# A change to a kernel

A Trainium2 kernel in raw Bass. Each change is traced through the code before it is run; then its result is given, and at the end why.

## The inputs

From the reference program:

~~~python
kernel_name = 'mk_early_fusion_embed_d1_tok_img512_r4_985651'
~~~

The reference program's inputs, by name, type and shape:

~~~text
x: float32 [4, 512, 64, 2]
x_txt: int32 [4, 77]
mask_BS_f1_0: float32 [4, 77]
L0_tok_w1: float32 [64, 8]
L0_tok_w2: float32 [64, 8]
L0_tok_w3: float32 [64, 64]
L0_tok_w4: float32 [64, 8]
L0_tok_w5: float32 [64, 8]
L0_tok_w6: float32 [64, 64]
L0_tok_w7: float32 [64, 8]
L0_tok_w8: float32 [64, 8]
L0_tok_w9: float32 [64, 64]
L0_tok_w10: float32 [64, 8]
L0_tok_w11: float32 [64, 8]
L0_tok_w12: float32 [64, 64]
L0_tok_alpha: float32 [1]
L0_tok_gamma: float32 [1]
L0_txt_item_emb: float32 [100001, 128]
L0_txt_pos_emb: float32 [200, 128]
L0_txt_Wq: float32 [4, 128, 128]
L0_txt_bq: float32 [4, 128]
L0_txt_Wk: float32 [4, 128, 128]
L0_txt_bk: float32 [4, 128]
L0_txt_Wv: float32 [4, 128, 128]
L0_txt_bv: float32 [4, 128]
L0_txt_Wo: float32 [4, 128, 128]
L0_txt_bo: float32 [4, 128]
L0_txt_ln1_g: float32 [4, 128]
L0_txt_ln1_b: float32 [4, 128]
L0_txt_ln2_g: float32 [4, 128]
L0_txt_ln2_b: float32 [4, 128]
L0_txt_W1: float32 [4, 128, 512]
L0_txt_b1: float32 [4, 512]
L0_txt_W2: float32 [4, 512, 128]
L0_txt_b2: float32 [4, 128]
L0_txt_lnf_g: float32 [128]
L0_txt_lnf_b: float32 [128]
L0_attn_W_q: float32 [128, 128]
L0_attn_W_k: float32 [128, 128]
L0_attn_W_v: float32 [512, 128]
L0_attn_W_out: float32 [128, 512]
L0_ffn_ln_g: float32 [128]
L0_ffn_ln_b: float32 [128]
L0_ffn_Wq: float32 [128, 128]
L0_ffn_Wk: float32 [128, 128]
L0_ffn_Wv: float32 [128, 128]
L0_ffn_Wo: float32 [128, 128]
L0_ffn_qn_g: float32 [64]
L0_ffn_kn_g: float32 [64]
L0_ffn_gate_W: float32 [128, 8]
L0_ffn_gate_b: float32 [8]
L0_ffn_W1: float32 [8, 128, 512]
L0_ffn_b1: float32 [8, 512]
L0_ffn_W2: float32 [8, 512, 128]
L0_ffn_b2: float32 [8, 128]
~~~

## The kernel

This version passes the check below. Parts that the changes do not touch are left out, as marked.

~~~python
from contextlib import ExitStack
import concourse.bass as bass
from concourse import mybir
F32 = mybir.dt.float32
F32R = mybir.dt.float32r
BF16 = mybir.dt.bfloat16
I32 = mybir.dt.int32
U32 = mybir.dt.uint32
ALU = mybir.AluOpType
ACT = mybir.ActivationFunctionType
AX = mybir.AxisListType
P = 128
BATCH, TOK, CH = 4, 512, 64
TXT = 77
D = 2 * CH
TT = TOK // P
TILES = TT + 1
T = TOK + TXT
ROWS = [P] * TT + [TXT]
NEG = -1.0e30
DQ = CH // 8
UNITS = 4 * TT
LAYERS, HEADS, HD, FF = 4, 8, 16, 512
SEQ4 = BATCH * TXT
KT = FF // P
LH, LD, LV = 8, 16, 64
# ... lines 27 to 32 left out
TILES_ALL = BATCH * TILES
# ... lines 34 to 43 left out
def fusion_kernel(nc, A, out):
    ctx = ExitStack()
    with ctx:
# ... lines 47 to 50 left out
        TP = TILES * P
# ... lines 52 to 62 left out
        ident = sb("ident", [P, P])
# ... lines 64 to 67 left out
        hmask = sb("hmask", [P, HEADS])
# ... lines 69 to 77 left out
        rs_l = sb("rs_l", [P, TILES_ALL])
        nb_l = sb("nb_l", [P, TILES_ALL])
# ... lines 80 to 88 left out
        sT = sb("sT", [P, 2, TP])
# ... lines 90 to 93 left out
        ones = sb("ones", [P, T])
# ... lines 95 to 124 left out
        xT = sb1("xT", [P, TOK])
        qT = sb1("qT", [P, TOK], F32R)
        kT = sb1("kT", [P, TOK], F32R)
        v_tok = sb1("v_tok", [P, TT, 4 * CH])
        prob = sb1("prob", [P, 2, TOK])
        probT = sb1("probT", [P, 2, TOK])
# ... lines 131 to 167 left out
        gact = sb1("gact", [P, KT, SEQ4])
        w1_raw = sb1("w1_raw", [P, 2, EF])
        first_half.close()
        y_all = sb("y_all", [P, POS])
        y_h = sb("y_h", [P, POS], F32R)
        y_l = sb("y_l", [P, POS], F32R)
        linear_part = ExitStack()
        def sb2(name, shape, dt=F32):
# ... lines 176 to 188 stand in the diff
        lsbd = sb2("lsbd", [P, 2, LH * LV])
        linear_part.close()
        w2_h = sb("w2_h", [P, E * EK, D], F32R)
        w2_l = sb("w2_l", [P, E * EK, D], F32R)
        attention_part = ExitStack()
        def sb3(name, shape, dt=F32):
            return attention_part.enter_context(nc.sbuf_tensor(name, shape, dt))
        CHUNKS = [(0, 3), (3, TILES)]
        BANK_LQ, BANK_LTXT, BANK_LK, BANK_LV = 0, 1, 2, 3
        COL_LK, COL_LQ = P, 2 * P
# ... lines 199 to 204 left out
        fq = sb3("fq", [P, 2, FH, T])
        fk = sb3("fk", [P, 2, T])
        fp = sb3("fp", [P, 2, T])
        fpn = sb3("fpn", [P, 2, T])
# ... lines 209 to 212 left out
        foT = sb3("foT", [P, 2, T])
        attention_part.close()
        hid = sb("hid", [P, 4, TOK])
        hid_h = sb("hid_h", [P, 2, EK, TOK], F32R)
        hid_l = sb("hid_l", [P, 2, EK, TOK], F32R)
        gated = sb("gated", [P, 2, TOK])
        acc = sb("acc", [P, TOK])
# ... lines 220 to 223 left out
        ps = ctx.enter_context(nc.psum_tensor("ps", [P, 8, 512], F32))
        psf = ps[:, :, :].rearrange("p b n -> p (b n)")
        def banks(first, width, rows_=P):
            return psf[0:rows_, first * 512:first * 512 + width]
        S = {}
        for n in ("""const_pool x_loaded qk_weights qk_repeated qk_high params txt_ids txt_embed params_later setup_psum setup_done
# ... lines 230 to 236 left out
                  stat_tok rstd_lin stat_h rstd_h
                  la_norm la_normT la_hT la_qk la_min la_exp la_feat la_vfull la_vdone la_qz la_den la_rden la_rT la_q
                  la_ktps la_ktok la_qbd la_at la_masked la_ot la_lo la_state la_sbd la_y seq_tile lin_free
# ... lines 240 to 259 left out
        def nth(turn, per_turn, k):
            return turn * per_turn + k
        def add_bias(pool, rows_, l):
            pool.tensor_tensor(tx_res[:, :, :], tx[:, :, :],
                               rows_[:, bass.ds(l, 1), :].broadcast_to([TXT, BATCH, D]), ALU.add).then_inc(S["tx_resid"], 1)
        @block.sync
        def _(sp):
# ... lines 267 to 278 left out
            def param(dst, src):
                sp.dma_start(dst, src).then_inc(S["params"], 16)
# ... lines 281 to 288 left out
            def later(dst, src):
                sp.dma_start(dst, src).then_inc(S["params_later"], 16)
# ... lines 291 to 295 left out
            def layer_weights(l, first=False):
                for dst, src, loaded, used, per in (
# ... lines 298 to 309 left out
                    sp.dma_start(dst, s).then_inc(S[loaded], 16)
# ... lines 311 to 321 left out
            def load(signal, dst, src):
                sp.dma_start(dst, src).then_inc(S[signal], 16)
# ... lines 324 to 349 left out
            def spread_gates(c, first=False):
                for e in range(E):
                    if not first:
                        sp.wait_ge(S["acc_used"], nth(c, E, e + 1 - E))
                    sp.dma_start(gate_b[:, e, :], gimg_rows[e:e + 1, bass.ds(c * TOK, TOK)].partition_broadcast(P)).then_inc(gate_in[e], 16)
            def store_chunk(b):
                sp.wait_ge(S["chunk_done"], nth(b, 1, 1))
                sp.dma_start(out[bass.ds(b, 1), 0:TOK, :].rearrange("a (t p) c -> p (a t) c", p=P), seq[:, bass.ds(b * TILES, TT), :]).then_inc(S["stored"], 16)
# ... lines 358 to 366 left out
            for b, r0, tile_, p0, n in TXT_PIECES:
                sp.dma_start(out[b, TOK + r0:TOK + r0 + n, :], txt_acc[p0:p0 + n, tile_, :]).then_inc(S["stored"], 16)
            sp.wait_ge(S["stored"], 16 * (BATCH + len(TXT_PIECES)))
        @block.gpsimd
        def _(pool):
# ... lines 372 to 402 left out
            pool.memset(ones[:, :], 1.0)
            pool.memset(causal01[:, :], 1.0)
            pool.memset(sT[:, :, :], 0.0)
# ... lines 406 to 414 left out
            pool.affine_select(out=hmask[:, :], in_=hmask[:, :], compare_op=ALU.is_ge, fill=0.0,
                               base=0, pattern=[[-HD, HEADS]], channel_multiplier=1)
            pool.drain()
            pool.affine_select(out=hmask[:, :], in_=hmask[:, :], compare_op=ALU.is_gt, fill=0.0,
                               base=HD, pattern=[[HD, HEADS]], channel_multiplier=-1)
            pool.drain().then_inc(S["const_pool"], 1)
            def rstd_txt(turn, k):
                pool.wait_ge(S["tx_stat"], nth(turn, 2, k))
                pool.tensor_tensor(tx_ve[:, :], tx_mv[:, :, 1], eps[0:TXT, 0:BATCH], ALU.add)
                pool.drain()
                pool.tensor_tensor(tx_rs[:, :], tx_ve[:, :], neghalf[0:TXT, 0:BATCH], ALU.pow).then_inc(S["tx_rstd"], 1)
            def deviations(tiles, n):
                pool.tensor_tensor(va_l[:, tiles], mv_l[:, tiles, 1], eps[:, 0:n], ALU.add)
                pool.tensor_tensor(nb_l[:, tiles], mv_l[:, tiles, 0], minus[:, 0:n], ALU.mult)
                pool.drain()
                pool.tensor_tensor(rs_l[:, tiles], va_l[:, tiles], neghalf[:, 0:n], ALU.pow)
                pool.drain()
                pool.tensor_tensor(nb_l[:, tiles], nb_l[:, tiles], rs_l[:, tiles], ALU.mult).then_inc(S["rstd_lin"], 1)
# ... lines 433 to 442 left out
                pool.wait_ge(S["stat_tok"], nth(l, 1, 1))
                tiles = bass.ds(l * TILES, TT)
                deviations(tiles, TT)
                rstd_txt(l, 3)
            pool.wait_ge(S["stat_tok"], BATCH + 1)
            deviations(slice(TT, TILES_ALL, TILES), BATCH)
            with pool.Fori(0, PAIRS) as p:
# ... lines 450 to 458 stand in the diff
                pool.wait_ge(S["stat_h"], nth(p, 1, 1))
                tiles = bass.ds(p * 2 * TILES, 2 * TILES)
                pool.tensor_tensor(va_f[:, tiles], mv_f[:, tiles, 1], eps[:, 0:2 * TILES], ALU.add)
                pool.drain()
                pool.tensor_tensor(rs_f[:, tiles], va_f[:, tiles], neghalf[:, 0:2 * TILES], ALU.pow)
                pool.drain()
                pool.tensor_tensor(vb_f[:, tiles], rs_f[:, tiles], rs_f[:, tiles], ALU.mult)
                pool.drain()
                pool.tensor_tensor(vb_f[:, tiles], vb_f[:, tiles], mv_f[:, tiles, 1], ALU.mult)
                pool.drain()
                pool.tensor_tensor(vb_f[:, tiles], vb_f[:, tiles], eps[:, 0:2 * TILES], ALU.add)
# ... lines 470 to 472 left out
                pool.tensor_tensor(rs_f[:, tiles], rs_f[:, tiles], va_f[:, tiles], ALU.mult)
                pool.tensor_tensor(nb_f[:, tiles], mv_f[:, tiles, 0], minus[:, 0:2 * TILES], ALU.mult)
                pool.drain()
                pool.tensor_tensor(nb_f[:, tiles], nb_f[:, tiles], rs_f[:, tiles], ALU.mult).then_inc(S["rstd_h"], 1)
            pool.wait_ge(S["block_params"], 16 * (6 + E))
            with pool.Fori(0, PAIRS) as p:
                for g, (t0, t1) in enumerate(CHUNKS):
                    for s in range(2):
                        pool.wait_ge(S["fa_ss"], nth(p, 2 * TILES, 2 * (t1 - 1) + s + 1))
                        pool.tensor_tensor(ss[:, s, t0:t1, :], ss[:, s, t0:t1, :], tiny[:, 0:4 * (t1 - t0)].rearrange("p (t h) -> p t h", h=4), ALU.add)
# ... lines 483 to 488 left out
                for s in range(2):
                    pool.wait_ge(S["y_high"], nth(p, 2, s + 1))
                    for cols in (bass.ds((2 * p + s) * TOK, TOK), bass.ds(BATCH * TOK + (2 * p + s) * TXT, TXT)):
                        op = pool.tensor_tensor(y_l[:, cols], y_all[:, cols], y_h[:, cols].bitcast(F32), ALU.subtract)
                    op.then_inc(S["y_split"], 1)
        @block.tensor
        def _(pe):
            def transpose(dst, src, rows_in):
                return pe.transpose(dst, src, ident[0:rows_in, 0:rows_in])
# ... lines 498 to 502 left out
            def tok_project_qk(b):
                pe.wait_ge(S["xT_ready"], nth(b, 1, 1))
                for k, bank in enumerate((BANK_Q, BANK_K)):
                    pe.matmul(ps[:, bank, :], w_qk[:, k, :, :].rearrange("p a r -> p (a r)"), xT[:, :], start=True, stop=True).then_inc(S["proj_full"], 1)
# ... lines 507 to 670 left out
            def turn_tiles(s, tiles):
                for i in tiles:
                    r = ROWS[i]
                    c0 = 4 * s * 512 + i * P
                    mm = transpose(psf[:, c0:c0 + r], xn[0:r, s, i, :], r)
                return mm
            BO, BS, BA = 0, 2, 4
            PAIR_ROWS = P // 4
            def la_scores(p, s, i):
                r = ROWS[i]
# ... lines 681 to 683 left out
                for g in range(4):
                    rows_ = slice(g * PAIR_ROWS, (g + 1) * PAIR_ROWS)
                    mm = pe.matmul(ps[0:r, BA + g, 0:2 * r], lk[rows_, s, i * P:i * P + r],
                                   lqbd[rows_, s, :, 0:r], start=True, stop=True)
                mm.then_inc(S["la_at"], 1)
            def la_outputs(p, s, i):
                r = ROWS[i]
                bank = BO + s
                if i >= 1:
                    pe.wait_ge(S["la_sbd"], nth(p, 2 * TT, 2 * (i - 1) + s + 1))
                    pe.wait_ge(S["seq_tile"], nth(p, 2 * TILES, 2 * (i - 1) + s + 1))
                    for g in range(4):
                        pe.matmul(ps[:, bank, g * r:(g + 1) * r], lsbd[:, s, g * P:(g + 1) * P], lq[:, s, i * P:i * P + r],
                                  start=(g == 0), stop=False, skip_group_check=True)
                pe.wait_ge(S["la_masked"], nth(p, 2 * TILES, 2 * i + s + 1))
                for h in range(LH):
                    p0, g = LV * (h % 2), h // 2
                    mm = pe.matmul(ps[p0:p0 + LV, bank, g * r:(g + 1) * r], lv[0:r, s, i, h * LV:(h + 1) * LV],
                                   la[0:r, s, h, 0:r], start=(i == 0 and h < 2), stop=True, skip_group_check=True)
                mm.then_inc(S["la_ot"], 1)
            def la_state(p, s, i):
                if i >= 1:
                    pe.wait_ge(S["la_sbd"], nth(p, 2 * TT, 2 * (i - 1) + s + 1))
                for g in range(4):
                    rows_ = slice(g * PAIR_ROWS, (g + 1) * PAIR_ROWS)
                    mm = pe.matmul(ps[rows_, BS + s, 0:2 * LV], lktok[:, s, i, rows_], lv[:, s, i, 2 * g * LV:2 * (g + 1) * LV],
                                   start=(i == 0), stop=(i == TT - 1), skip_group_check=True)
                mm.then_inc(S["la_state"], 1)
            def la_project(p, s, i):
                r = ROWS[i]
# ... lines 714 to 718 left out
            with pe.Fori(0, PAIRS) as p:
                for s in range(2):
                    pe.wait_ge(S["lin_free"], nth(p, 2, s + 1))
                    pe.wait_ge(S["la_norm"], nth(p, 4, s + 1))
                    turn_tiles(s, range(TT)).then_inc(S["la_normT"], 1)
                w_query, w_key = w_lT[:, 0:P], w_lT[:, P:2 * P]
                for s in range(2):
# ... lines 726 to 765 stand in the diff
                        for s in range(2):
                            la_project(p, s, i - 1)
                    la_scores(p, 1, i)
                    for s in range(2):
                        la_outputs(p, s, i)
                        if i < TT:
                            la_state(p, s, i)
# ... lines 773 to 777 left out
            def fa_scores(p, n):
                i, h, s = units[n]
                r, width = ROWS[i], min((i + 1) * P, T)
# ... lines 781 to 787 left out
                c0 = 4 * s * 512 + i * P
                pe.matmul(psf[0:r, c0:c0 + r], identb[0:r, 0:r], causalb[0:r, 0:r],
# ... lines 790 to 792 left out
            def fa_turn(p, n):
                i, h, s = units[n]
                r = ROWS[i]
# ... lines 796 to 798 left out
                for j in range(i + 1):
                    c = ROWS[j]
                    mm = transpose(ps[0:c, 4 * s + 2, j * r:(j + 1) * r], fpn[0:r, s, j * P:j * P + c], r)
                mm.then_inc(S["fa_pt"], 1)
            def fa_values(p, n):
                i, h, s = units[n]
                r = ROWS[i]
# ... lines 806 to 809 left out
                for j in range(i + 1):
                    c = ROWS[j]
# ... lines 812 to 815 left out
            with pe.Fori(0, PAIRS) as p:
                for s in range(2):
                    pe.wait_ge(S["y_done"], nth(p, 2, s + 1))
                    pe.wait_ge(S["fa_xn"], nth(p, 2, s + 1))
                    turn_tiles(s, range(TILES)).then_inc(S["fa_xT"], 1)
# ... lines 821 to 828 left out
                for g, (t0, t1) in enumerate(CHUNKS):
                    for s in range(2):
                        pe.wait_ge(S["fa_norm"], nth(p, 4, 2 * g + s + 1))
                        for part in range(2):
                            for i in range(t0, t1):
                                r = ROWS[i]
                                c0 = (4 * s + 2 * part) * 512 + i * P
# ... lines 836 to 900 left out
        def _(dve):
# ... lines 902 to 909 left out
            def tok_queries_keys(b):
                for k, (dst, high, bank, ready) in enumerate(((qT, q_high, BANK_Q, "q_ready"), (kT, k_high, BANK_K, "k_ready"))):
                    dve.wait_ge(S["qk_high"], nth(b, 2, k + 1))
                    dve.scalar_tensor_tensor(dst[:, :], high[:, :].bitcast(F32), low_rows[:, k:k + 1], ps[:, bank, :],
                                             ALU.mult, ALU.add).then_inc(S[ready], 1)
# ... lines 915 to 920 left out
            def tok_out(b, n):
# ... lines 922 to 925 left out
                if a % 2 == 0:
                    dve.tensor_scalar(intra[:, s, :], o, rsum[:, n:n + 1], mix[:, s:s + 1], ALU.mult, ALU.mult).then_inc(S["out_done"], 1)
                else:
                    dst = seq[:, bass.ds(b * TILES + i, 1), s * CH:(s + 1) * CH]
                    dve.scalar_tensor_tensor(dst, o.unsqueeze(1), rsum[:, n:n + 1], intra[:, s, :].unsqueeze(1), ALU.mult, ALU.add).then_inc(S["out_done"], 1)
# ... lines 931 to 942 left out
            def scale_turned(l, k, g, c):
                dve.wait_ge(S["tx_normT"], nth(l, 2, k))
                dve.tensor_scalar(hT[:, :], ps[:, BANK_TX, 0:SEQ4], vcol[:, bass.ds(VEC[g] + l, 1)], vcol[:, bass.ds(VEC[c] + l, 1)],
                                  ALU.mult, ALU.add).then_inc(S["tx_hT"], 1)
            def txt_kbd(l, b):
                dve.scalar_tensor_tensor(
# ... lines 949 to 951 left out
                    hmask[:, :].unsqueeze(2).broadcast_to([P, HEADS, TXT]), ALU.add, ALU.mult).then_inc(S["tx_kbd"], 1)
# ... lines 953 to 959 left out
            def txt_shift(l, b):
# ... lines 961 to 964 left out
                dve.tensor_tensor(ts[:, b, :].rearrange("p (g h t) -> p g h t", g=2, h=HEADS // 2), scores,
                                  tnm[:, b, :].rearrange("p (g h) -> p g h", g=2).unsqueeze(3).broadcast_to([TXT, 2, HEADS // 2, TXT]),
                                  ALU.add).then_inc(S["tx_shift"], 1)
            def txt_context(l, b):
# ... lines 969 to 972 left out
                dve.tensor_tensor(tctx[:, b, :].rearrange("p (h d) -> p h d", h=HEADS), o[:, :, 0:HD],
                                  trs[:, b, :].unsqueeze(2).broadcast_to([TXT, HEADS, HD]), ALU.mult).then_inc(S["tx_ctx"], 1)
# ... lines 975 to 1029 left out
            dve.tensor_reduce(low_rows[:, :], low_sel[:, :, :], AX.X, ALU.add)
            dve.wait_ge(S["qk_weights"], 16 * 12)
            for part in range(3):
                cols = slice(part * DQ, (part + 1) * DQ)
                dve.tensor_scalar(w_qk[:, 0, :, cols], w_qk_in[:, 0, :, :], DQ ** -0.5, None, ALU.mult)
                dve.tensor_copy(w_qk[:, 1, :, cols], w_qk_in[:, 1, :, :])
# ... lines 1036 to 1039 left out
            dve.tensor_reduce(hpair[:, :], hmask[:, :].rearrange("p (g j) -> p j g", j=2), AX.X, ALU.add)
            dve.wait_ge(S["setup_psum"], 1)
            dve.tensor_copy(vcol[:, :], ps[:, 7, 0:NVEC[0]])
            dve.tensor_scalar(padrow[:, :, :], padrow[:, :, :], 0.0, NEG, ALU.is_equal, ALU.mult)
            dve.drain()
            dve.tensor_tensor(tmask[:, :, :], padrow[:, :, :], causal_t[:, :].unsqueeze(1).broadcast_to([TXT, BATCH, TXT]), ALU.add)
            dve.tensor_scalar(bq4[:, :], vcol[:, VEC["bq"]:VEC["bq"] + LAYERS], HD ** -0.5, None, ALU.mult)
            dve.wait_ge(S["txt_embed"], 16 * BATCH)
            dve.tensor_tensor(tx[:, :, :], tx[:, :, :], pos[:, :].unsqueeze(1).broadcast_to([TXT, BATCH, D]), ALU.add)
# ... lines 1049 to 1054 left out
            dve.drain()
            dve.tensor_tensor(tx_n[:, :, :], tx_n[:, :, :], lnf_g[:, :].unsqueeze(1).broadcast_to([TXT, BATCH, D]), ALU.mult)
            dve.drain()
            dve.tensor_tensor(seq[0:TXT, TT::TILES, :], tx_n[:, :, :], lnf_b[:, :].unsqueeze(1).broadcast_to([TXT, BATCH, D]), ALU.add)
            dve.drain()
            for b in range(BATCH):
                dve.bn_stats(st5[:, 0, b, :], seq[:, b * TILES + TT, :])
            dve.drain()
# ... lines 1063 to 1097 stand in the diff
                dve.tensor_tensor(la[0:r, s, :, 0:r].rearrange("p (g h) t -> p g h t", g=4),
                                  ps[0:r, 4:8, 0:2 * r].rearrange("p g (h t) -> p g h t", h=2),
                                  causal01[0:r, 0:r].unsqueeze(1).unsqueeze(1).broadcast_to([r, 4, 2, r]),
                                  ALU.mult).then_inc(S["la_masked"], 1)
            def la_keep_state(p, s, i):
                dve.wait_ge(S["la_state"], nth(p, 2 * TT, 2 * i + s + 1))
                dve.tensor_tensor(lsbd[:, s, :].rearrange("p (g h v) -> p g h v", g=4, h=2),
                                  ps[:, 2 + s, 0:2 * LV].rearrange("p (h v) -> p h v", h=2).unsqueeze(1).broadcast_to([P, 4, 2, LV]),
                                  hmask[:, :].rearrange("p (g h) -> p g h", g=4).unsqueeze(3).broadcast_to([P, 4, 2, LV]), ALU.mult).then_inc(S["la_sbd"], 1)
            def la_residual(p, s, i):
                r = ROWS[i]
                dve.wait_ge(S["la_y"], nth(p, 2 * TILES, 2 * i + s + 1))
# ... lines 1110 to 1124 stand in the diff
                        for s in range(2):
                            la_residual(p, s, i - 1)
                    la_mask(p, 1, i)
                    if i < TT:
                        for s in range(2):
                            la_keep_state(p, s, i)
                    if i >= 1:
                        dve.drain()
# ... lines 1133 to 1149 left out
            for h in range(FH):
                rows_ = slice(h * FD, (h + 1) * FD)
                dve.scalar_tensor_tensor(qkg[rows_, h:h + 1], vcol_f[rows_, VEC["qn"]:VEC["qn"] + 1], FD ** 0.5,
                                         vcol_f[rows_, VEC["kn"]:VEC["kn"] + 1], ALU.mult, ALU.mult)
            dve.drain()
            units = [(i, h, s) for i in TILE_ORDER for h in range(FH) for s in range(2)]
            def rowmax(p, n):
                i, h, s = units[n]
                r, width = ROWS[i], min((i + 1) * P, T)
                dve.wait_ge(S["fa_s"], nth(p, FU, n + 1))
                dve.tensor_reduce(fnm[0:r, n:n + 1], banks(4 * s, width, r), AX.X, ALU.max, negate=True).then_inc(S["fa_max"], 1)
            def scale(p, n):
                i, h, s = units[n]
                r, width = ROWS[i], min((i + 1) * P, T)
                dve.wait_ge(S["fa_exp"], nth(p, FU, n + 1))
                dve.reciprocal(frs[0:r, n:n + 1], fsum[0:r, n:n + 1])
# ... lines 1166 to 1168 left out
                dve.tensor_scalar(fpn[0:r, s, 0:width], fp[0:r, s, 0:width], frs[0:r, n:n + 1], None, ALU.mult).then_inc(S["fa_pn"], 1)
            def copy_pT(p, n):
                i, h, s = units[n]
                r = ROWS[i]
# ... lines 1173 to 1180 left out
            with dve.Fori(0, PAIRS) as p:
                for s in range(2):
                    dve.wait_ge(S["fa_xT"], nth(p, 2, s + 1))
                    dve.tensor_scalar(sT[:, s, 0:T], banks(4 * s, T), vcol_f[:, VEC["fg"]:VEC["fg"] + 1],
                                      vcol_f[:, VEC["fc"]:VEC["fc"] + 1], ALU.mult, ALU.add).then_inc(S["fa_hT"], 1)
                def lengths(i):
# ... lines 1187 to 1190 left out
                    for s in range(2):
                        dve.tensor_reduce(ss[:, s, i, :], sq[:, s, i, :].rearrange("p (h d) -> p h d", d=FD), AX.X, ALU.add).then_inc(S["fa_ss"], 1)
                for i in range(TILES):
                    lengths(i)
                for g, (t0, t1) in enumerate(CHUNKS):
                    for s in range(2):
                        dve.wait_ge(S["fa_rs"], nth(p, 4, 2 * g + s + 1))
                        qk4 = qkv[:, s, t0:t1, 0:2 * D].rearrange("p t (h d) -> p t h d", d=FD)
                        dve.tensor_tensor(qk4, qk4, ssr[:, s, t0:t1, :].unsqueeze(3).broadcast_to([P, t1 - t0, 2 * FH, FD]), ALU.mult).then_inc(S["fa_norm"], 1)
                for s in range(2):
                    dve.wait_ge(S["fa_T"], nth(p, 4, 2 * s + 1))
                    for h in range(FH):
                        dve.tensor_scalar(fq[:, s, h, :], banks(4 * s, T), qkg[:, h:h + 1], None, ALU.mult).then_inc(S["fa_qT"], 1)
# ... lines 1204 to 1224 left out
            dve.tensor_tensor(lg[:, :, :], lg[:, :, :], lgm[:, :].unsqueeze(2).broadcast_to([P, GT, E]), ALU.add).then_inc(S["g_shift"], 1)
# ... lines 1226 to 1247 left out
            def experts(c, rows, first=False):
# ... lines 1249 to 1259 left out
                def gated_product(e):
                    dve.wait_ge(gate_in[e], nth(c, 16, 16))
                    dve.wait_ge(S["down"], nth(c, E, e + 1))
                    dst = acc[:, 0:width] if e == 0 else gated[:, e % 2, 0:width]
                    dve.scalar_tensor_tensor(dst, ps[:, 4 + (e + 1) % 2, 0:width], vcol_f[:, VEC["b2"] + e:VEC["b2"] + e + 1],
                                             gate_b[:, e, 0:width], ALU.add, ALU.mult).then_inc(S["acc_used"], 1)
# ... lines 1266 to 1296 left out
        def _(act):
# ... lines 1298 to 1303 left out
            def tok_probT(b, n):
                act.wait_ge(S["probT_full"], nth(b, UNITS, n + 1))
                act.activation(probT[:, n % 2, :], ps[:, BANK_T, :], ACT.Copy).then_inc(S["probT_ready"], 1)
# ... lines 1307 to 1309 left out
            def txt_pT(l, b, g):
                act.wait_ge(S["tx_pt"], nth(l, 2 * BATCH, 2 * b + g + 1))
                act.activation(tpT[:, b, g * HALF:(g + 1) * HALF], ps[0:TXT, BANK_TPT, 0:HALF], ACT.Copy).then_inc(S["tx_pT"], 1)
# ... lines 1313 to 1317 left out
            def tok_xT(b):
                act.wait_ge(S["proj_full"], nth(b, 5, 1))
                act.activation(xT[:, :], ps[:, BANK_XT, :], ACT.Copy).then_inc(S["xT_ready"], 1)
            def tok_high(b):
                for k, (high, bank) in enumerate(((q_high, BANK_Q), (k_high, BANK_K))):
                    act.wait_ge(S["proj_full"], nth(b, 5, k + 2))
                    act.activation(high[:, :], ps[:, bank, :], ACT.Copy).then_inc(S["qk_high"], 1)
            def first_loop_turn(t, last=False):
                act.wait_ge(S["proj_full"], nth(t, 5, 4))
                act.activation(v_tok[:, 0:2, :], ps[:, BANK_V, :], ACT.Copy).then_inc(S["va_ready"], 1)
                act.wait_ge(S["proj_full"], nth(t, 5, 5))
                act.activation(v_tok[:, 2:4, :], ps[:, BANK_V + 1, :], ACT.Copy).then_inc(S["vb_ready"], 1)
                for n in range(UNITS + 2):
# ... lines 1331 to 1337 left out
                    if n == AT_CTX_TURN:
                        act.wait_ge(S["tx_ct"], nth(t, 1, 1))
                        act.activation(cT[:, :], ps[:, BANK_TX, 0:SEQ4], ACT.Copy).then_inc(S["tx_cT"], 1)
# ... lines 1341 to 1359 left out
            act.activation(w_lT[:, :], banks(0, 6 * P), ACT.Copy)
            act.activation(vcol_f[:, :], ps[:, 3, 0:NVEC[1]], ACT.Copy)
            act.activation(w_loT[:, :, :], ps[:, 2, :].rearrange("p (g n) -> p g n", g=4), ACT.Copy)
            act.drain().then_inc(S["l_wT_done"], 1)
            def normalise5(p, s, tiles, rs, nb, done):
                for i in tiles:
                    k = (2 * p + s) * TILES + i
                    op = act.activation(xn[:, s, i, :], seq[:, bass.ds(k, 1), :].rearrange("p a d -> p (a d)"), ACT.Identity,
                                        bias=nb[:, bass.ds(k, 1)], scale=rs[:, bass.ds(k, 1)])
                op.then_inc(S[done], 1)
            with act.Fori(0, PAIRS) as p:
                act.wait_ge(S["rstd_lin"], BATCH)
                for s in range(2):
                    normalise5(p, s, range(TT), rs_l, nb_l, "la_norm")
                for s in range(2):
                    act.wait_ge(S["la_normT"], nth(p, 4, s + 1))
                    act.activation(sT[:, s, 0:TOK], ps[:, 4 * s, :], ACT.Copy).then_inc(S["la_hT"], 1)
                def exps(s, text):
                    cols = slice(TOK, T) if text else slice(0, TOK)
                    for k, part in enumerate((lt1, lt2)):
                        act.wait_ge(S["la_min"], nth(p, 8, 4 * text + 2 * s + k + 1))
                        act.activation(part[:, s, cols], part[:, s, cols], ACT.Exp).then_inc(S["la_exp"], 1)
                def values(i):
# ... lines 1383 to 1406 stand in the diff
                        act.wait_ge(S["la_ot"], nth(p, 2 * TILES, 2 * i + s + 1))
                        act.activation(lo[:, s, :, 0:r], ps[:, s, 0:4 * r].rearrange("p (g t) -> p g t", g=4), ACT.Copy).then_inc(S["la_lo"], 1)
            act.sem_inc(S["y_done"], 2)
            units = [(i, h, s) for i in TILE_ORDER for h in range(FH) for s in range(2)]
            def exp(p, n):
                i, h, s = units[n]
                r, width = ROWS[i], min((i + 1) * P, T)
# ... lines 1414 to 1416 left out
                act.activation(fp[0:r, s, 0:width], banks(4 * s, width, r), ACT.Exp, bias=fnm[0:r, n:n + 1],
                               accum_out=fsum[0:r, n:n + 1]).then_inc(S["fa_exp"], 1)
            def copy_pT(p, n):
                i, h, s = units[n]
                r = ROWS[i]
# ... lines 1422 to 1424 left out
                if i < TT:
                    act.activation(fpT[:, s, 0:(i + 1) * r], ps[:, 4 * s + 2, 0:(i + 1) * r], ACT.Copy).then_inc(S["fa_pT_act"], 1)
                else:
                    act.activation(fpT[:, s, 0:TT * r], ps[:, 4 * s + 2, 0:TT * r], ACT.Copy)
                    act.activation(fpT[0:r, s, TT * r:(TT + 1) * r], ps[0:r, 4 * s + 2, TT * r:(TT + 1) * r], ACT.Copy).then_inc(S["fa_pT_act"], 1)
            def copy_oT(p, n):
                i, h, s = units[n]
                if h == FH - 1:
                    r = ROWS[i]
                    act.wait_ge(S["fa_o"], nth(p, FU, n + 1))
                    for k in range(FH):
                        rows_ = slice(k * FD, (k + 1) * FD)
                        op = act.activation(foT[rows_, s, i * P:i * P + r], ps[rows_, 4 * s + 3, k * P:k * P + r], ACT.Copy)
                    op.then_inc(S["fa_oT"], 1)
            with act.Fori(0, PAIRS) as p:
                act.wait_ge(S["rstd_h"], nth(p, 1, 1))
                for s in range(2):
                    normalise5(p, s, range(TILES), rs_f, nb_f, "fa_xn")
                for i in range(TILES):
                    for s in range(2):
                        act.wait_ge(S["fa_qkv"], nth(p, 2 * TILES, 2 * i + s + 1))
                        act.activation(qkv[:, s, i, :], ps[:, 4 * s + 2 + i % 2, 0:3 * D], ACT.Copy).then_inc(S["fa_qkv_sb"], 1)
                for s in range(2):
                    act.wait_ge(S["fa_T"], nth(p, 4, 2 * s + 2))
                    act.activation(fk[:, s, :], banks(4 * s + 2, T), ACT.Copy).then_inc(S["fa_kT"], 1)
# ... lines 1450 to 1456 left out
                for s in range(2):
                    act.wait_ge(S["y_ps"], nth(p, 2, s + 1))
                    act.activation(y_all[:, bass.ds((2 * p + s) * TOK, TOK)], ps[:, 4 * s, :], ACT.Copy)
                    act.activation(y_all[:, bass.ds(BATCH * TOK + (2 * p + s) * TXT, TXT)], ps[:, 4 * s + 1, 0:TXT], ACT.Copy).then_inc(S["y_done"], 1)
# ... lines 1461 to 1493 left out
~~~

## The check

Each version is built for the chip and then run in the instruction-level simulator with its race detector on. The run must end, and the outputs must be finite and agree with the reference within bounds. A version can fail by a data race, a semaphore race, a deadlock, NaN or inf, wrong values, a read of memory that it has not written, or a refusal by the build. The simulator fills memory that was never written with NaN and refuses most reads of bytes that still belong to an earlier tile.

## Change 1, to the kernel above

~~~diff
--- before.py
+++ after.py
@@ -176,13 +176,13 @@
             return linear_part.enter_context(nc.sbuf_tensor(name, shape, dt))
         lt1 = sb2("lt1", [P, 2, T])
         lt2 = sb2("lt2", [P, 2, T])
-        lz = sb2("lz", [P, 2, TP])
+        lz = sb2("lz", [P, 2, T])
+        lqz = sb2("lqz", [P, 2, T])
         lq = sb2("lq", [P, 2, T])
         lk = sb2("lk", [P, 2, T])
         lv = sb2("lv", [P, 2, TILES, LH * LV])
         lktok = sb2("lktok", [P, 2, TT, P])
         lden = sb2("lden", [P, 2, TILES, LH])
-        lrexp = sb2("lrexp", [P, 2, TILES, LH, LD])
         lqbd = sb2("lqbd", [P, 2, 2, P])
         la = sb2("la", [P, 2, LH, P])
         lo = sb2("lo", [P, 2, 4, P])
@@ -450,9 +450,11 @@
                 for i in range(TILES):
                     for s in range(2):
                         if i == 0:
-                            pool.wait_ge(S["la_q"], nth(p, 2, s + 1))
+                            pool.wait_ge(S["la_q"], nth(p, 3, s + 1))
                         else:
                             pool.wait_ge(S["la_at"], nth(p, 2 * TILES, 2 * i + s - 1))
+                        if i == TT:
+                            pool.wait_ge(S["la_q"], nth(p, 3, 3))
                         r = ROWS[i]
                         pool.tensor_tensor(lqbd[:, s, :, 0:r], lq[:, s, i * P:i * P + r].unsqueeze(1).broadcast_to([P, 2, r]),
                                            hpair[:, :].unsqueeze(2).broadcast_to([P, 2, r]), ALU.mult).then_inc(S["la_qbd"], 1)
@@ -726,40 +728,64 @@
                     pe.wait_ge(S["la_hT"], nth(p, 4, s + 1))
                     for w, bank in ((w_key, BANK_LK), (w_query, BANK_LQ)):
                         pe.matmul(ps[:, 4 * s + bank, :], w, sT[:, s, 0:TOK], start=True, stop=True).then_inc(S["la_qk"], 1)
-                for i in range(TILES):
+                for s in range(2):
+                    pe.wait_ge(S["la_norm"], nth(p, 4, s + 3))
+                    turn_tiles(s, [TT]).then_inc(S["la_normT"], 1)
+                def values(i):
                     for s in range(2):
                         if i >= 1:
                             pe.wait_ge(S["la_vdone"], nth(p, 2 * TILES, 2 * (i - 1) + s + 1))
                         pe.matmul(ps[:, 4 * s + BANK_LV, :], sT[:, s, i * P:(i + 1) * P], w_lT[:, 2 * P:6 * P], start=True, stop=True).then_inc(S["la_vfull"], 1)
-                    if i == 1:
-                        for s in range(2):
-                            pe.wait_ge(S["la_norm"], nth(p, 4, s + 3))
-                            turn_tiles(s, [TT]).then_inc(S["la_normT"], 1)
-                    if i == 3:
-                        for s in range(2):
-                            pe.wait_ge(S["la_hT"], nth(p, 4, s + 3))
-                            for w, col in ((w_key, COL_LK), (w_query, COL_LQ)):
-                                pe.matmul(ps[:, 4 * s + BANK_LTXT, col:col + TXT], w, sT[:, s, TOK:T], start=True, stop=True).then_inc(S["la_qk"], 1)
-                for s in range(2):
-                    pe.wait_ge(S["la_feat"], nth(p, 8, 2 * s + 2))
+                def turn_keys(s):
+                    pe.wait_ge(S["la_feat"], nth(p, 8, 2 * s + 1))
                     for i in range(TT):
                         mm = transpose(ps[:, 4 * s + BANK_LK, i * P:(i + 1) * P], lk[:, s, i * P:(i + 1) * P], P)
                     mm.then_inc(S["la_ktps"], 1)
-                for s in range(2):
-                    pe.wait_ge(S["la_qz"], nth(p, 2, s + 1))
-                    for i in range(TILES):
-                        mm = pe.matmul(ps[:, 4 * s + BANK_LQ, i * LH:(i + 1) * LH], lz[:, s, i * P:(i + 1) * P], hmask[:, :], start=True, stop=True)
+                def denominators(s):
+                    pe.wait_ge(S["la_qz"], nth(p, 3, s + 1))
+                    for i in range(TT):
+                        mm = pe.matmul(ps[:, BANK_LQ + s, i * LH:(i + 1) * LH], lqz[:, s, i * P:(i + 1) * P], hmask[:, :], start=True, stop=True)
                     mm.then_inc(S["la_den"], 1)
+                def denominators_text():
+                    pe.wait_ge(S["la_qz"], nth(p, 3, 3))
+                    for s in range(2):
+                        mm = pe.matmul(ps[0:TXT, BANK_LK, s * LH:(s + 1) * LH], lqz[:, s, TOK:T], hmask[:, :], start=True, stop=True)
+                    mm.then_inc(S["la_den"], 1)
+                def spread(dst, s, i):
+                    r = ROWS[i]
+                    return pe.matmul(dst, lden[0:r, s, i, :].unsqueeze(2).broadcast_to([r, LH, LD]), ident[0:r, 0:r], start=True, stop=True)
+                def spread_image(s):
+                    pe.wait_ge(S["la_rden"], nth(p, 3, s + 1))
+                    for i in range(TT):
+                        mm = spread(ps[:, BANK_LQ + s, i * P:(i + 1) * P], s, i)
+                    mm.then_inc(S["la_rT"], 1)
+                def spread_text():
+                    pe.wait_ge(S["la_rden"], nth(p, 3, 3))
+                    for s in range(2):
+                        mm = spread(ps[:, BANK_LK, (1 + s) * P:(1 + s) * P + TXT], s, TT)
+                    mm.then_inc(S["la_rT"], 1)
+                values(0)
+                for s in range(2):
+                    pe.wait_ge(S["la_hT"], nth(p, 4, s + 3))
+                    for w, col in ((w_key, COL_LK), (w_query, COL_LQ)):
+                        pe.matmul(ps[:, 4 * s + BANK_LTXT, col:col + TXT], w, sT[:, s, TOK:T], start=True, stop=True).then_inc(S["la_qk"], 1)
+                turn_keys(0)
+                values(1)
+                values(2)
+                denominators(0)
+                turn_keys(1)
+                values(3)
+                spread_image(0)
+                pe.wait_ge(S["la_feat"], nth(p, 8, 6))
+                denominators(1)
+                values(4)
+                spread_image(1)
+                pe.wait_ge(S["la_ktok"], nth(p, 2, 1))
+                denominators_text()
+                spread_text()
                 pe.wait_ge(S["la_vdone"], nth(p, 2 * TILES, 2 * TILES))
-                for s in range(2):
-                    pe.wait_ge(S["la_rden"], nth(p, 2, s + 1))
-                    pe.wait_ge(S["la_ktok"], nth(p, 2, s + 1))
-                    for i in range(TILES):
-                        r = ROWS[i]
-                        c0 = (4 * s + 2) * 512 + i * P
-                        mm = transpose(psf[:, c0:c0 + r], lrexp[0:r, s, i, :, :].rearrange("p h d -> p (h d)"), r)
-                    mm.then_inc(S["la_rT"], 1)
-                pe.wait_ge(S["la_q"], nth(p, 2, 2))
+                pe.wait_ge(S["la_ktok"], nth(p, 2, 2))
+                pe.wait_ge(S["la_feat"], nth(p, 8, 8))
                 for i in range(TILES):
                     la_scores(p, 0, i)
                     if i >= 1:
@@ -1063,35 +1089,47 @@
             for b in range(BATCH):
                 op = dve.bn_aggr(mv_l[:, b * TILES + TT, :], st5[:, 0, b, :])
             op.then_inc(S["stat_tok"], 1)
-            dve.memset(lz[:, :, T:TP], 0.0)
-            def la_features(p, s, text):
-                k0 = 4 * text + 2 * s
-                cols = slice(TOK, T) if text else slice(0, TOK)
+            def la_cols(text):
+                return slice(TOK, T) if text else slice(0, TOK)
+            def la_source(s, text, k):
                 if text:
-                    src = [ps[:, 4 * s + BANK_LTXT, c:c + TXT] for c in (COL_LK, COL_LQ)]
-                else:
-                    src = [ps[:, 4 * s + bank, :] for bank in (BANK_LK, BANK_LQ)]
-                for k, part in enumerate((lt1, lt2)):
-                    dve.wait_ge(S["la_qk"], nth(p, 8, k0 + (2 if text else k + 1)))
-                    dve.tensor_scalar(part[:, s, cols], src[k], 0.0, None, ALU.min).then_inc(S["la_min"], 1)
-                for k, (part, feat) in enumerate(((lt1, lk), (lt2, lq))):
-                    dve.wait_ge(S["la_exp"], nth(p, 8, k0 + k + 1))
-                    dve.scalar_tensor_tensor(feat[:, s, cols], src[k], 0.0, part[:, s, cols], ALU.max, ALU.add).then_inc(S["la_feat"], 1)
-            def la_running(p):
+                    c = (COL_LK, COL_LQ)[k]
+                    return ps[:, 4 * s + BANK_LTXT, c:c + TXT]
+                return ps[:, 4 * s + (BANK_LK, BANK_LQ)[k], :]
+            def la_below(p, s, text, k):
+                dve.wait_ge(S["la_qk"], nth(p, 8, 4 * text + 2 * s + (2 if text else k + 1)))
+                part = (lt1, lt2)[k]
+                dve.tensor_scalar(part[:, s, la_cols(text)], la_source(s, text, k), 0.0, None, ALU.min).then_inc(S["la_min"], 1)
+            def la_feature(p, s, text, k):
+                part, feat = ((lt1, lk), (lt2, lq))[k]
+                dve.wait_ge(S["la_exp"], nth(p, 8, 4 * text + 2 * s + k + 1))
+                dve.scalar_tensor_tensor(feat[:, s, la_cols(text)], la_source(s, text, k), 0.0, part[:, s, la_cols(text)],
+                                         ALU.max, ALU.add).then_inc(S["la_feat"], 1)
+            def la_running(s, text):
+                cols = la_cols(text)
+                dve.tensor_tensor_scan(lz[:, s, cols], ones[:, cols], lk[:, s, cols], lz[:, s, TOK - 1:TOK] if text else 0.0, ALU.mult, ALU.add)
+            def la_key_sums(s, text):
+                cols = la_cols(text)
+                return dve.tensor_tensor(lqz[:, s, cols], lz[:, s, cols], lq[:, s, cols], ALU.mult)
+            def la_reciprocal(p, s):
+                dve.wait_ge(S["la_den"], nth(p, 3, s + 1))
+                den = lden[:, s, 0:TT, :]
+                dve.tensor_scalar(den, ps[:, BANK_LQ + s, 0:TT * LH].rearrange("p (t h) -> p t h", h=LH), 1e-6, None, ALU.max)
                 dve.drain()
-                for s in range(2):
-                    dve.tensor_tensor_scan(lz[:, s, 0:T], ones[:, :], lk[:, s, :], 0.0, ALU.mult, ALU.add)
+                dve.reciprocal(den, den).then_inc(S["la_rden"], 1)
+            def la_reciprocal_text(p):
+                dve.wait_ge(S["la_den"], nth(p, 3, 3))
+                den = lden[0:TXT, :, TT, :]
+                dve.tensor_scalar(den, ps[0:TXT, BANK_LK, 0:2 * LH].rearrange("p (s h) -> p s h", h=LH), 1e-6, None, ALU.max)
                 dve.drain()
-                for s in range(2):
-                    dve.tensor_tensor(lz[:, s, 0:T], lz[:, s, 0:T], lq[:, s, :], ALU.mult).then_inc(S["la_qz"], 1)
-            def la_reciprocal(p, s):
-                dve.wait_ge(S["la_den"], nth(p, 2, s + 1))
-                den = lden[:, s, :, :]
-                dve.tensor_scalar(den, ps[:, 4 * s + BANK_LQ, 0:TILES * LH].rearrange("p (t h) -> p t h", h=LH), 1e-6, None, ALU.max)
-                dve.drain()
-                dve.reciprocal(den, den)
-                dve.drain()
-                dve.tensor_copy(lrexp[:, s, :, :, :], den.unsqueeze(3).broadcast_to([P, TILES, LH, LD])).then_inc(S["la_rden"], 1)
+                dve.reciprocal(den, den).then_inc(S["la_rden"], 1)
+            def la_divide(p, s):
+                dve.wait_ge(S["la_rT"], nth(p, 3, s + 1))
+                dve.tensor_tensor(lq[:, s, 0:TOK], ps[:, BANK_LQ + s, :], lq[:, s, 0:TOK], ALU.mult).then_inc(S["la_q"], 1)
+            def la_divide_text(p):
+                dve.wait_ge(S["la_rT"], nth(p, 3, 3))
+                dve.tensor_tensor(lq[:, :, TOK:T], ps[:, BANK_LK, P:3 * P].rearrange("p (s t) -> p s t", s=2)[:, :, 0:TXT], lq[:, :, TOK:T],
+                                  ALU.mult).then_inc(S["la_q"], 1)
             def la_mask(p, s, i):
                 r = ROWS[i]
                 dve.wait_ge(S["la_at"], nth(p, 2 * TILES, 2 * i + s + 1))
@@ -1110,15 +1148,36 @@
                 at_ = seq[0:r, bass.ds((2 * p + s) * TILES + i, 1), :]
                 dve.tensor_tensor(at_, ps[0:r, s, 0:D].unsqueeze(1), at_, ALU.add).then_inc(S["seq_tile"], 1)
             with dve.Fori(0, PAIRS) as p:
-                for text in (0, 1):
-                    for s in range(2):
-                        la_features(p, s, text)
-                la_running(p)
-                for s in range(2):
-                    la_reciprocal(p, s)
-                for s in range(2):
-                    dve.wait_ge(S["la_rT"], nth(p, 2, s + 1))
-                    dve.tensor_tensor(lq[:, s, :], banks(4 * s + 2, T), lq[:, s, :], ALU.mult).then_inc(S["la_q"], 1)
+                la_below(p, 0, 0, 0)
+                la_below(p, 0, 0, 1)
+                la_feature(p, 0, 0, 0)
+                la_below(p, 1, 0, 0)
+                la_feature(p, 0, 0, 1)
+                la_running(0, 0)
+                la_below(p, 1, 0, 1)
+                la_feature(p, 1, 0, 0)
+                dve.drain()
+                la_key_sums(0, 0).then_inc(S["la_qz"], 1)
+                la_feature(p, 1, 0, 1)
+                la_running(1, 0)
+                for s in range(2):
+                    for k in range(2):
+                        la_below(p, s, 1, k)
+                la_reciprocal(p, 0)
+                la_key_sums(1, 0).then_inc(S["la_qz"], 1)
+                for s in range(2):
+                    for k in range(2):
+                        la_feature(p, s, 1, k)
+                dve.drain()
+                la_divide(p, 0)
+                for s in range(2):
+                    la_running(s, 1)
+                la_reciprocal(p, 1)
+                la_key_sums(0, 1)
+                la_key_sums(1, 1).then_inc(S["la_qz"], 1)
+                la_divide(p, 1)
+                la_reciprocal_text(p)
+                la_divide_text(p)
                 for i in range(TILES):
                     la_mask(p, 0, i)
                     if i >= 1:
@@ -1383,24 +1442,26 @@
                     for s in range(2):
                         act.wait_ge(S["la_vfull"], nth(p, 2 * TILES, 2 * i + s + 1))
                         act.activation(lv[:, s, i, :], ps[:, 4 * s + BANK_LV, :], ACT.Copy).then_inc(S["la_vdone"], 1)
+                def keys(s):
+                    act.wait_ge(S["la_ktps"], nth(p, 2, s + 1))
+                    act.activation(lktok[:, s, :, :], ps[:, 4 * s + BANK_LK, :].rearrange("p (t d) -> p t d", t=TT), ACT.Copy).then_inc(S["la_ktok"], 1)
+                act.wait_ge(S["rstd_lin"], BATCH + 1)
+                for s in range(2):
+                    normalise5(p, s, [TT], rs_l, nb_l, "la_norm")
                 exps(0, 0)
-                values(0)
-                exps(1, 0)
-                values(1)
-                act.wait_ge(S["rstd_lin"], BATCH + 1)
-                for s in range(2):
-                    normalise5(p, s, [TT], rs_l, nb_l, "la_norm")
                 for s in range(2):
                     act.wait_ge(S["la_normT"], nth(p, 4, s + 3))
                     act.activation(sT[:, s, TOK:T], ps[:, 4 * s + BANK_LTXT, 0:TXT], ACT.Copy).then_inc(S["la_hT"], 1)
-                values(2)
-                values(3)
+                exps(1, 0)
+                values(0)
+                values(1)
                 exps(0, 1)
                 exps(1, 1)
+                keys(0)
+                values(2)
+                keys(1)
+                values(3)
                 values(4)
-                for s in range(2):
-                    act.wait_ge(S["la_ktps"], nth(p, 2, s + 1))
-                    act.activation(lktok[:, s, :, :], ps[:, 4 * s + BANK_LK, :].rearrange("p (t d) -> p t d", t=TT), ACT.Copy).then_inc(S["la_ktok"], 1)
                 for i in range(TILES):
                     for s in range(2):
                         r = ROWS[i]
~~~

### Trace

1. Hunks in order.
 - SBUF: `lz` shrinks to T columns, `lqz` is added, `lrexp` is dropped.
 - Pool: `la_q` goes to 3 per turn, and a wait for the third is added at `i == TT`.
 - PE: the text turn moves ahead of the values. `turn_keys`, `denominators`, `spread_*` and the text forms are interleaved. `la_qz`, `la_den`, `la_rden` and `la_rT` become 3 per turn. The `la_q` wait is replaced by `la_ktok` 2 and `la_feat` 8.
 - DVE functions: `la_features` is split, the scan runs in image and text parts, and the reciprocals and divisions are split.
 - DVE loop: a new hand-made order with few drains.
 - ACT: text normalisation first, `keys(s)` between the values.

2. Space. Per partition `lz` loses 2·(640−589)·4 = 408 bytes, `lqz` adds 4712, and `lrexp` frees 2·5·8·16·4 = 5120. The total falls.

3. Counts, with p = 0.
 - `la_min` on DVE: s0 image 1, 2; s1 image 3, 4; text 5 to 8. ACT waits `4 * text + 2 * s + k + 1`, which matches.
 - `la_feat`: (0,0,0)=1, (0,0,1)=2, (1,0,0)=3, (1,0,1)=4, then text 5 to 8. `turn_keys` waits 1 and 3, the key features.
 - `la_den`, `la_rden`, `la_rT` and `la_q` each rise in the order image 0, image 1, text, on one producing engine each. At p = 1 every base becomes 3. No mixed increments appear.

4. Could the new order deadlock?
 - ACT normalises text before `exps(0, 0)`, needing only Pool's `rstd_lin`. PE then turns the text, ACT copies it, and `la_hT` reaches 4.
 - PE does `values(0)` and the text projections, then `turn_keys(0)` on `la_feat` 1. `values(1)` needs ACT's `values(0)` after `exps(1, 0)`, whose `la_min` 3 and 4 come without anything later from PE.
 - `denominators(0)` needs `la_qz` 1, hence `la_exp` 3, which is available. `values(3)` needs ACT's `values(2)` after text exps and `keys(0)`. The text minima follow `la_running(1, 0)`, and `la_ktps` 1 has already fired.
 - `spread_image(0)` needs `la_reciprocal(p, 0)`, fed by `la_den` 1. `denominators(1)` needs `la_qz` 2 and `la_feat` 6. DVE's `la_divide(p, 0)` needs `la_rT` 1, issued before. The text chain follows. The chain ends.

5. PSUM banks.
 - Bank 0: `denominators(0)` overwrites LQ after `la_qz` 1, which follows feature (0,0,1). The spread follows `la_rden` 1, after the denominator read.
 - Bank 1: `denominators(1)` writes into the bank of s0's text projections, and `spread_image(1)` overwrites them; `pe.wait_ge(S["la_feat"], nth(p, 8, 6))` is exactly their last reader.
 - Bank 2: `denominators_text` waits for `la_ktok` 1, the ACT copy of the turned keys. `spread_text` uses columns 128–204 and 256–332 after `la_rden` 3.
 - Banks 4 to 7 before the scores: `la_feat` 8, `la_ktok` 2 and all `la_vdone` cover LQ, LTXT, LK and LV of s1.
 - Banks 0 to 3 later: outputs wait `la_masked`, which DVE produces after the divisions. The next turn's banks come behind `lin_free`, whose increment lies in left-out lines.

6. Operands and values. `spread` computes `lden` broadcast, transposed, times identity: out[(h,d), t] = lden[t, h], the factor wanted. Text uses r = 77 rows, and `lden[0:TXT, :, TT, :]` fills those. Is a three-dimensional stationary operand with a zero step accepted? The moving side already takes a 3-D form in `lqbd[rows_, s, :, 0:r]`; for the stationary side the Trainium skill does not say, so some build risk remains. `la_divide_text` reads only columns that were written and has one PSUM input. `lqz` text reads stop at T, so the dropped padding memset is not needed. The scan's start `lz[:, s, TOK - 1:TOK]` is a [P, 1] operand carrying the image sum forward.

7. Dropped PE wait on `la_q`. PE reads `lq` in `la_outputs`; Pool's `lqbd` for that tile follows `la_q`, and at `i == TT` Pool waits for 3. The wait on `la_qbd` stands in left-out lines 681–683. For text, `la_masked` from DVE also comes after `la_divide_text` in that queue.

8. Same-engine reads on DVE, listed by order.
 (1) below 0/lt1; (2) below 0/lt2; (3) `la_feature(p, 0, 0, 0)` writes `lk[:, 0, 0:512]`; (4) below 1/lt1; (5) `la_feature(p, 0, 0, 1)` writes `lq[:, 0, 0:512]`; (6) `la_running(0, 0)` reads `lk[:, 0, 0:512]` and writes `lz`; (7) below 1/lt2; (8) `la_feature(p, 1, 0, 0)`; (9) drain; (10) `la_key_sums(0, 0)`.
 Is (3) ordered before (6)? There is no `drain` between them. The old `la_running` began with `dve.drain()`, and that one is gone. Does a wait on DVE in between descend from `la_feat` 1? (4) waits `la_qk` 3, a PE projection made before PE ever waits on `la_feat`. (5) waits `la_exp` 2, which ACT raises after `la_min` 2, the completion of (2). Neither descends from (3). So the scan reads `lk` with only queue order behind it.

9. Does queue order suffice? The Trainium skill on VectorE says its drain between ops does not make a same-engine read-after-write safe; it also reports that on silicon one intervening op removed the stale read. Two ops intervene here, so hardware would probably return the right bytes. The check, however, needs an ordering. The kernel itself drains across intervening ops: after `la_residual` come `la_mask(p, 1, i)` and the state copies, and then still `dve.drain()`. That leaves (3) to (6) as an unordered pair.

10. The other DVE pairs. (6) to (10) and (5) to (10) have the drain at (9). `lk` of s1 from (8) to `la_running(1, 0)` has it too. `la_key_sums(1, 0)` has the drain inside `la_reciprocal(p, 0)`. Text features to text scans have the explicit drain; text scans to text key sums have the one in `la_reciprocal(p, 1)`. The `lq` divisions follow drains after their features. Every pair is covered except the first `lk` one, which makes the omission look like an oversight.

11. Weighing. Banks, counts and progress close. The fault met first is the scan of `lk[:, 0, 0:512]` with neither drain nor semaphore after its writer, in the first turn on every schedule. It becomes a race if the detector does not take queue order as completion; a smaller risk is the build's view of the broadcast stationary operand. The forecast is a data race on `lk`.

Verdict before the run: it fails with a data race (chance of passing: 36 in 100).

### Result

The version was refused by the build.

~~~text
AssertionError: matmul: the stationary operand (lhsT) lowers to [[80, 128], [1, 8], [0, 16]], which must be a [K, M] pattern with exactly one free dimension (got 3 dims including the partition dim); slice or rearrange lhsT so its free dims merge (the compiler back end: "RHS AP can only have one free dimension")
  line 496, in fusion_kernel: @block.tensor
  line 778, in _: spread_image(0)
  line 760, in spread_image: mm = spread(ps[:, BANK_LQ + s, i * P:(i + 1) * P], s, i)
  line 756, in spread: return pe.matmul(dst, lden[0:r, s, i, :].unsqueeze(2).broadcast_to([r, LH, LD]), ident[0:r, 0:r], start=True, stop=True)
~~~

## Trying a fix

The message refuses the stationary operand of `spread`, the build risk left open in step 6. `lden[0:r, s, i, :]` has partition step 2·5·8 = 80 and step 1 over the 8 heads; `broadcast_to([r, LH, LD])` adds a step 0 over 16. Steps 1 and 0 cannot merge into one free dimension, and `spread_image(0)` is simply the first caller; `spread_text` has the same fault. The change set it off by deleting the expanded copy and feeding PE the broadcast. A repair can supply 128 consecutive columns. Restoring `lrexp` would cost 5120 bytes, while `lt1[:, s, 0:TOK]` is dead once the image key feature has read it. It can hold four tiles of 128, and after the image spreads its first 128 columns can hold text. The undrained scan of step 8 is closed too.

~~~diff
--- before.py
+++ after.py
@@ -754,5 +754,6 @@
                 def spread(dst, s, i):
                     r = ROWS[i]
-                    return pe.matmul(dst, lden[0:r, s, i, :].unsqueeze(2).broadcast_to([r, LH, LD]), ident[0:r, 0:r], start=True, stop=True)
+                    c0 = (i % TT) * P
+                    return transpose(dst, lt1[0:r, s, c0:c0 + P], r)
                 def spread_image(s):
                     pe.wait_ge(S["la_rden"], nth(p, 3, s + 1))
@@ -1117,5 +1118,8 @@
                 dve.tensor_scalar(den, ps[:, BANK_LQ + s, 0:TT * LH].rearrange("p (t h) -> p t h", h=LH), 1e-6, None, ALU.max)
                 dve.drain()
-                dve.reciprocal(den, den).then_inc(S["la_rden"], 1)
+                dve.reciprocal(den, den)
+                dve.drain()
+                dve.tensor_copy(lt1[:, s, 0:TOK].rearrange("p (t h d) -> p t h d", h=LH, d=LD),
+                                den.unsqueeze(3).broadcast_to([P, TT, LH, LD])).then_inc(S["la_rden"], 1)
             def la_reciprocal_text(p):
                 dve.wait_ge(S["la_den"], nth(p, 3, 3))
@@ -1123,5 +1127,8 @@
                 dve.tensor_scalar(den, ps[0:TXT, BANK_LK, 0:2 * LH].rearrange("p (s h) -> p s h", h=LH), 1e-6, None, ALU.max)
                 dve.drain()
-                dve.reciprocal(den, den).then_inc(S["la_rden"], 1)
+                dve.reciprocal(den, den)
+                dve.drain()
+                dve.tensor_copy(lt1[0:TXT, :, 0:P].rearrange("p s (h d) -> p s h d", d=LD),
+                                den.unsqueeze(3).broadcast_to([TXT, 2, LH, LD])).then_inc(S["la_rden"], 1)
             def la_divide(p, s):
                 dve.wait_ge(S["la_rT"], nth(p, 3, s + 1))
@@ -1154,4 +1161,5 @@
                 la_below(p, 1, 0, 0)
                 la_feature(p, 0, 0, 1)
+                dve.drain()
                 la_running(0, 0)
                 la_below(p, 1, 0, 1)
~~~

Each turned operand is now a plain slice of 128 columns, the form the old `lrexp` transposes had, and no semaphore count or buffer size changes. `la_divide` waits for `la_rT` 1 and 2 before the text copy overwrites `lt1`, and `la_rT` 3 comes before the next turn's minima. The remaining risks are a fault that the refusal hid, and left-out guards for later buffers placed over the changed layout. A pass is likelier than not. Chance of passing: 75 in 100.

The patched version passed the check.

The run confirms that contiguous slices of `lt1` are accepted and that the reuse of `lt1` raises no race; the patched version was not run on a chip. The patch cures the refusal for the check. It gives up the direct spread from `lden`: the expanding copies return, now three in each turn with a drain before each, while `lrexp` stays removed. The drain before `la_running(0, 0)` was not tested alone, so its need is not proven.

## Why change 1 failed

The rule comes from the message: a matmul's stationary operand must lower to a [K, M] pattern with exactly one free dimension. Before the change, `dve.tensor_copy` wrote the broadcast out into `lrexp`, and PE turned the flattened, contiguous copy.

On a chip. The build refuses this version, so no program exists and nothing reaches a chip.

The trace in hindsight. Step 6 asked "Is a three-dimensional stationary operand with a zero step accepted?" and reached the right line, but took comfort from `lqbd[rows_, s, :, 0:r]`. That is the moving operand, which says nothing about the stationary one. Step 11 then ranked this as "a smaller risk" below a race, although a build refusal precedes any simulation.

The printed code pointed the other way. The stationary operand `w_qk[:, k, :, :].rearrange("p a r -> p (a r)")` is flattened before the call, and the removed transposes flattened `lrexp` too.

Steps 8 to 10 correctly found no drain between the write and the scan of `lk[:, 0, 0:512]`. The refusal came before any simulation, and the patched version has a drain there, so no run shows whether the detector would report the pair.

To carry over. When a change feeds a new view, such as a broadcast, into a matmul as the stationary operand, write out its steps and counts and check that the free dimensions merge into one. A multi-dimensional moving operand elsewhere in the kernel does not show that the stationary side accepts the same form.
